# A change to a kernel

A Trainium2 kernel in raw Bass. Each change is traced through the code before it is run; then its result is given, and at the end why.

## The inputs

The reference program's inputs, by name, type and shape:

~~~text
dense_ctx: float32 [1024, 16]
ids: int32 [1024, 39]
tbl_0: float32 [125000, 16]
tbl_1: float32 [1000, 16]
tbl_2: float32 [1250, 16]
tbl_3: float32 [12500, 16]
tbl_4: float32 [1000, 16]
tbl_5: float32 [12500, 16]
tbl_6: float32 [125000, 16]
tbl_7: float32 [1000, 16]
tbl_8: float32 [125000, 16]
tbl_9: float32 [125000, 16]
tbl_10: float32 [12500, 16]
tbl_11: float32 [12500, 16]
tbl_12: float32 [1000, 16]
tbl_13: float32 [125000, 16]
tbl_14: float32 [1250, 16]
tbl_15: float32 [1250, 16]
tbl_16: float32 [12500, 16]
tbl_17: float32 [125000, 16]
tbl_18: float32 [125000, 16]
tbl_19: float32 [1250, 16]
tbl_20: float32 [1000, 16]
tbl_21: float32 [12500, 16]
tbl_22: float32 [125000, 16]
tbl_23: float32 [1250, 16]
tbl_24: float32 [12500, 16]
tbl_25: float32 [125000, 16]
tbl_26: float32 [12500, 16]
tbl_27: float32 [1000, 16]
tbl_28: float32 [1000, 16]
tbl_29: float32 [125000, 16]
tbl_30: float32 [1250, 16]
tbl_31: float32 [12500, 16]
tbl_32: float32 [125000, 16]
tbl_33: float32 [1250, 16]
tbl_34: float32 [1250, 16]
tbl_35: float32 [12500, 16]
tbl_36: float32 [1250, 16]
tbl_37: float32 [1250, 16]
tbl_38: float32 [125000, 16]
W_top1: float32 [272, 512]
b_top1: float32 [512]
W_top2: float32 [512, 256]
b_top2: float32 [256]
W_top3: float32 [256, 1]
L0_rec_W0: float32 [1521, 128]
L0_rec_W1: float32 [2496, 128]
L0_rec_W2: float32 [2496, 128]
L0_rec_b0: float32 [128]
L0_rec_b1: float32 [128]
L0_rec_b2: float32 [128]
~~~

## The kernel

This version passes the check below. Parts that the changes do not touch are left out, as marked.

~~~python
from contextlib import ExitStack
import concourse.bass as bass
from concourse import mybir
F32 = mybir.dt.float32
F32R = mybir.dt.float32r
I32 = mybir.dt.int32
U32 = mybir.dt.uint32
ALU = mybir.AluOpType
ACT = mybir.ActivationFunctionType
AX = mybir.AxisListType
P = 128
B, F, D, L = 1024, 39, 16, 128
H = L // 2
Q = H // 2
NB = B // P
DQ = 4
N = DQ * P
STEPS = B * D // N
PER_B = D // DQ
K = 3
R0 = K * F
T0 = 7
R0_LAST = 2 * F
XR = F + T0 * K - 1
XW = F + T0 * K - 2
NQ = 9
DN = 16
M1, M2 = 512, 256
KINDS = "GFGFDGFGFF" + "FGFGDFGFGF" + "FGFF"
UNITS = len(KINDS)
A_END, C_END = 10, 20
FIRST, LAST = -3, STEPS - 1
LOOP = 8
LOOPED = (1, 25)
NZ, NH, NL = 8, 4, 4
LAG_SUB = 2
def present(r, u):
    if u < A_END:
        return -1 <= r <= STEPS - 2
    if u < C_END:
        return 0 <= r <= STEPS - 1
    return -3 <= r <= STEPS - 4
def kind(r, u):
    k = KINDS[u]
    return "D" if k == "G" and r < 0 else k
ORDER = [(r, u) for r in range(FIRST, LAST + 1) for u in range(UNITS) if present(r, u)]
NUM = {ru: g for g, ru in enumerate(ORDER)}
SPLIT = [ru for ru in ORDER if kind(*ru) != "F"]
SNUM = {ru: n for n, ru in enumerate(SPLIT)}
POOL_LO = {ru: n for n, ru in enumerate(ru for ru in SPLIT if kind(*ru) == "G")}
DVE_LO = {ru: n for n, ru in enumerate(ru for ru in SPLIT if kind(*ru) == "D")}
ZU = LOOP * UNITS
SU = LOOP * sum(k != "F" for k in KINDS)
GU = LOOP * KINDS.count("G")
DU = LOOP * KINDS.count("D")
RU = LOOP * 7
def z_slot(r, u):
    return NUM[r, u] % NZ
def z_before(r, u):
    g = NUM[r, u] - NZ
    return ORDER[g] if g >= 0 else None
def ring_before(r, u, ring):
    n = SNUM[r, u] - ring
    return SPLIT[n] if n >= 0 else None
def rows0(t):
    return R0 if t < T0 - 1 else R0_LAST
def runs(units):
    found = []
    for u in units:
        if found and (len(found[-1]) == 1 or u - found[-1][-1] == found[-1][-1] - found[-1][-2]):
            found[-1].append(u)
        else:
            found.append([u])
    return found
PAIRED = [u for u in range(UNITS) if u not in (A_END - 1, A_END) and u < C_END]
SPLIT_RUNS = [runs([u for u in PAIRED if (u < A_END) == (w == 0) and KINDS[u] != "F"]) for w in range(2)]
FULL_RUNS = [runs([u for u in PAIRED if (u < A_END) == (w == 0) and KINDS[u] == "F"]) for w in range(2)]
FIRST_FIELDS = 32
def cin_tower(nc, dense, ids, tables, w_top1, b_top1, w_top2, b_top2, w_top3, w0, w1, w2, b0, b1, b2, out):
    xT = nc.dram_tensor("xT", [STEPS, XR, N], F32, kind="Internal").ap()
    w0_cols = nc.dram_tensor("w0_cols", [F, XW, L], F32, kind="Internal").ap()
    w0_rows = nc.dram_tensor("w0_rows", [XW, F, L], F32, kind="Internal").ap()
    with ExitStack() as ctx:
        def sb(name, shape, dt=F32):
            return ctx.enter_context(nc.sbuf_tensor(name, shape, dt))
        def sem(name):
            return ctx.enter_context(nc.semaphore(name))
        curY = ctx.enter_context(nc.psum_tensor("curY", [P, N], F32))
        curM = [ctx.enter_context(nc.psum_tensor(f"curM{i}", [P, N], F32)) for i in range(2)]
        h1 = ctx.enter_context(nc.psum_tensor("h1", [P, 2 * N], F32))
        h2 = ctx.enter_context(nc.psum_tensor("h2", [P, 2 * N], F32))
        xk = ctx.enter_context(nc.psum_tensor("xk", [P, N], F32))
        ident = sb("ident", [P, P])
        idx = [sb(f"idx{i}", [P, F], I32) for i in range(2)]
        emb = [sb(f"emb{i}", [P, K * F * D]) for i in range(2)]
        xc = [sb(f"xc{i}", [F, N]) for i in range(2)]
        xs = sb("xs", [P, T0 * N])
        xr = [sb(f"xr{i}", [P, NQ * N]) for i in range(2)]
        xq = [sb(f"xq{i}", [P, 2 * N]) for i in range(2)]
        z = sb("z", [P, NZ, 2 * N])
        zh = sb("zh", [P, NH, 2 * N], F32R)
        zl = sb("zl", [P, NL, 2 * N], F32R)
        direct = [sb(f"direct{i}", [P, N]) for i in range(2)]
        last = [sb(f"last{i}", [P, N]) for i in range(2)]
        zq = sb("zq", [P, 2, P, PER_B])
        zs = sb("zs", [P, 2, B])
        dT = sb("dT", [7 * DN, B])
        wC = sb("wC", [P, P])
        bias0 = sb("bias0", [P, 1])
        bias1 = sb("bias1", [P, 1])
        bias2 = sb("bias2", [P, 1])
        bt1 = sb("bt1", [P, M1 // P])
        bt2 = sb("bt2", [P, M2 // P])
        wt3 = sb("wt3", [P, M2 // P])
        nf = KINDS.count("F")
        wf = sb("wf", [P, nf, 2, L])
        wh = sb("wh", [P, UNITS - nf, 2, L], F32R)
        wl = sb("wl", [P, UNITS - nf, 2, L], F32R)
        def full_at(u):
            return KINDS[:u].count("F")
        def split_at(u):
            return u - full_at(u)
        stage0 = xs[:, 0:T0 * L].rearrange("p (t l) -> p t l", l=L)
        stage0r = xs[:, T0 * L:2 * T0 * L].rearrange("p (t l) -> p t l", l=L)
        stage1 = xr[0][:, 0:20 * L].rearrange("p (t l) -> p t l", l=L)
        stage2 = xr[1][:, 0:20 * L].rearrange("p (t l) -> p t l", l=L)
        dn = z[:, 0, 0:NB * DN].rearrange("p (j c) -> p j c", c=DN)
        dn7 = z[:, 1, 0:NB * 7 * DN].rearrange("p (j g c) -> p j g c", g=7, c=DN)
        def staged(w, u):
            stage, at = (stage1, 2 * u) if w == 0 else (stage2, 2 * (u - A_END))
            return stage[:, at:at + 2, :]
        def staged_run(w, run):
            at = run[0] - w * A_END
            step = run[1] - run[0] if len(run) > 1 else 1
            pairs = (stage1, stage2)[w].rearrange("p (u a) l -> p u a l", a=2)
            return pairs[:, at:at + step * (len(run) - 1) + 1:step, :, :]
        def rows_of(u, a):
            if u >= C_END:
                return slice(0, rows0(2 * (u - C_END) + a))
            if (u, a) == (A_END - 1, 1):
                return slice(H, P)
            if (u, a) == (A_END, 1):
                return slice(0, H)
            return slice(0, P)
        def tiles_of(u):
            return 1 if u == UNITS - 1 else 2
        SPLIT0 = [u for u in range(C_END, UNITS) if KINDS[u] != "F"]
        HI_OPS = LO_OPS = len(SPLIT_RUNS[0]) + len(SPLIT_RUNS[1]) + len(SPLIT0)
        FULL_OPS = len(FULL_RUNS[0]) + len(FULL_RUNS[1]) + 4 + UNITS - C_END - len(SPLIT0)
        def split_rows(u):
            return R0 if u >= C_END else P
        CA, CB, CC = slice(0, N), slice(N, B - P), slice(B - P, B)
# ... lines 153 to 169 left out
        w2_loaded = sem("w2_loaded")
        w0_copied = sem("w0_copied")
        w0_zeroed = sem("w0_zeroed")
        w0_loaded = sem("w0_loaded")
        w0_summed = sem("w0_summed")
        w_hi = sem("w_hi")
        w_lo = sem("w_lo")
        w_full = sem("w_full")
        emb_copied = sem("emb_copied")
        turned = sem("turned")
        xc_copied = sem("xc_copied")
        xT_written = [sem(f"xT_written{i}") for i in range(2)]
        xs_loaded = [sem(f"xs_loaded{i}") for i in range(4)]
        xr_loaded = [[sem(f"xr_loaded{i}_{k}") for k in range(3)] for i in range(2)]
        xq_loaded = [sem(f"xq_loaded{i}") for i in range(2)]
        z_ready = sem("z_ready")
        z_used = sem("z_used")
        hi_ready = sem("hi_ready")
        lo_dve = sem("lo_dve")
        lo_pool = sem("lo_pool")
        read0 = sem("read0")
        read1 = sem("read1")
        read2 = sem("read2")
        sumA = sem("sumA")
        sumB = sem("sumB")
        allA = sem("allA")
        allB = sem("allB")
# ... lines 197 to 207 left out
        def l0_bank(s):
            return curM[0] if s == 1 else curY
        def xk_bank(s):
            return {1: h2[:, 0:N], 2: h2[:, N:2 * N]}.get(s, xk[:, :])
        def top_bank(i):
            return (h1[:, 0:N], h1[:, N:2 * N], curY[:, :], xk[:, :])[i % 4]
        def end_bank(i):
            return (h1[:, 0:N], h1[:, N:2 * N], curY[:, :], xk[:, :])[i]
        def top_cols(i):
            second = 4 <= i < 8 or 10 <= i < 12 or i == 13
            return (CB, B - P - N) if second else (CA, N)
        @block.gpsimd
        def _(pool):
            def load_ids(b, slot):
                pool.dma_start(idx[slot][:, :], ids[bass.ds(b * P, P), :]).then_inc(idx_loaded[slot], 16)
            def gather(f, slot, done):
                nc.gpsimd.indirect_dma_start(
                    out=emb[slot][:, f * D:(f + 1) * D], out_offset=None, in_=tables[f],
                    in_offset=bass.IndirectOffsetOnAxis(ap=idx[slot][:, f:f + 1].bitcast(U32), axis=0),
                ).then_inc(done, 16)
            def subtract(r, u, j):
                n = split_rows(u)
                before = ring_before(r, u, NL)
                if before is not None:
                    pool.wait_ge(z_used, NUM[before] + 1 + ZU * j)
                pool.wait_ge(hi_ready, SNUM[r, u] + 1 + SU * j)
                nc.gpsimd.tensor_tensor(zl[0:n, SNUM[r, u] % NL, :], z[0:n, z_slot(r, u), :],
                                        zh[0:n, SNUM[r, u] % NH, :], ALU.subtract).then_inc(lo_pool, 1)
            def round_(r, j=0):
                b = (r + 7) // 4
                part = (r + 7) % 4
                gathers = list(range(F * part // 4, F * (part + 1) // 4)) if 1 <= r <= 24 else []
                if gathers and r == 1:
                    pool.wait_ge(gathered_first, 16 * FIRST_FIELDS)
                    pool.wait_ge(gathered[0], 16 * (F - FIRST_FIELDS) + 16 * F * j)
                    load_ids(2 + 2 * j, 0)
                if gathers and part == 0:
                    pool.wait_ge(turned, 4 * (b - 1) + 8 * j)
                    pool.nop(nofuse=True)
                spread = [u for u in range(UNITS) if present(r, u)]
                f = 0
                for n, u in enumerate(spread):
                    if kind(r, u) == "G":
                        subtract(r, u, j)
                    if gathers and n == 2 and part == 0:
                        pool.wait_ge(idx_loaded[b % 2], 16 * (b // 2) + 16 * j)
                        pool.nop(nofuse=True)
                    while f < len(gathers) and (n - 2) * len(gathers) >= f * (len(spread) - 2) and n >= 2:
                        gather(gathers[f], b % 2, gathered[b % 2])
                        f += 1
                while f < len(gathers):
                    gather(gathers[f], b % 2, gathered[b % 2])
                    f += 1
                if r == 4:
                    pool.wait_ge(gathered[1], 16 * F + 16 * F * j)
                    load_ids(3 + 2 * j, 1)
            nc.gpsimd.memset(ident[:], 1.0).then_inc(ident_zeroed, 1)
            pool.wait_ge(ident_zeroed, 1)
            nc.gpsimd.affine_select(out=ident[:], in_=ident[:], compare_op=ALU.is_equal, fill=0.0, base=0,
                                    pattern=[[-1, P]], channel_multiplier=1).then_inc(ident_ready, 1)
            pool.wait_ge(first_idx_loaded[0], 16)
            for f in range(F):
                gather(f, 0, gathered_first if f < FIRST_FIELDS else gathered[0])
            pool.wait_ge(first_idx_loaded[1], 16)
            for f in range(F):
                gather(f, 1, gathered[1])
            round_(0)
            with pool.Fori(0, 3) as j:
                for r in range(1, 1 + LOOP):
                    round_(r, j)
            for r in range(LOOPED[1], LAST + 1):
                round_(r)
        @block.sync
        def _(sp):
            def write_x(t, slot):
                to = xT[bass.ds(t, 1), :, :].rearrange("o f c -> (o f) c")
                sp.dma_start(to[0:F, :], xc[slot][:, :]).then_inc(xT_written[slot], 16)
                sp.dma_start(to[F:XR, :], xc[slot][0:XR - F, :]).then_inc(xT_written[slot], 16)
            def load_xs(t, p):
                for k in range(K if p < 3 else 2):
                    nt = 2 if p < 3 else 1
                    src = bass.AP(xT.tensor, (t * XR + k + 2 * p * K) * N, [[N, F], [K * N, nt], [1, N]])
                    sp.dma_start(xs[k * F:(k + 1) * F, 2 * p * N:(2 * p + nt) * N].rearrange("p (t c) -> p t c", c=N),
                                 src).then_inc(xs_loaded[p], 16)
            def load_xr(t, slot, k):
                for a in range(4):
                    src = bass.AP(xT.tensor, (t * XR + 12 * k + a) * N, [[0, Q], [4 * N, 3], [1, N]])
                    sp.dma_start(xr[slot][a * Q:(a + 1) * Q, 3 * k * N:3 * (k + 1) * N].rearrange("p (q c) -> p q c", c=N),
                                 src).then_inc(xr_loaded[slot][k], 16)
            def load_xq(t, slot):
                for a in range(2):
                    src = bass.AP(xT.tensor, (t * XR + 4 * NQ + a) * N, [[0, H], [(2 - a) * N, 2], [1, N]])
                    sp.dma_start(xq[slot][a * H:(a + 1) * H, :].rearrange("p (q c) -> p q c", c=N),
                                 src).then_inc(xq_loaded[slot], 16)
            def round_(r, j=0):
                t = r + 3
                if t < STEPS:
                    sp.wait_ge(xc_copied, t + 1 + LOOP * j)
                    sp.nop(nofuse=True)
                    write_x(t + LOOP * j, t % 2)
                    sp.wait_ge(xT_written[t % 2], 32 * (t // 2 + 1) + 16 * LOOP * j)
                    sp.nop(nofuse=True)
                    for p in range(4):
                        sp.wait_ge(z_ready, NUM[r - 1, C_END + p] + 1 + ZU * j)
                        sp.nop(nofuse=True)
                        load_xs(t + LOOP * j, p)
                t = r + 2
                if t < STEPS:
                    sp.wait_ge(z_ready, NUM[r, A_END] + 1 + ZU * j)
                    sp.nop(nofuse=True)
                    load_xq(t + LOOP * j, t % 2)
                    for k in range(3):
                        sp.wait_ge(z_ready, NUM[r, A_END + 3 * k + 3] + 1 + ZU * j)
                        sp.nop(nofuse=True)
                        load_xr(t + LOOP * j, t % 2, k)
# ... lines 323 to 350 left out
            with nc.allow_non_contiguous_dma(reason="a few small columns"):
                sp.dma_start(bias0[:, :], b0.rearrange("(l o) -> l o", o=1)).then_inc(small_loaded, 16)
                sp.dma_start(bias1[:, :], b1.rearrange("(l o) -> l o", o=1)).then_inc(small_loaded, 16)
                sp.dma_start(bias2[:, :], b2.rearrange("(l o) -> l o", o=1)).then_inc(small_loaded, 16)
                sp.dma_start(bt1[:, :], b_top1.rearrange("(m p) -> p m", p=P)).then_inc(small_loaded, 16)
                sp.dma_start(bt2[:, :], b_top2.rearrange("(m p) -> p m", p=P)).then_inc(small_loaded, 16)
# ... lines 357 to 360 left out
            write_x(1, 1)
            sp.wait_ge(w_hi, HI_OPS)
            sp.wait_ge(w_lo, LO_OPS)
            sp.wait_ge(w_full, FULL_OPS)
            sp.wait_ge(xT_written[0], 32)
# ... lines 366 to 368 left out
            write_x(2, 0)
            sp.wait_ge(xT_written[1], 32)
            for p in range(4):
                sp.wait_ge(z_ready, NUM[-3, C_END + p] + 1)
                load_xs(1, p)
            for k in range(3):
                load_xr(0, 0, k)
            load_xq(0, 0)
            sp.wait_ge(xT_written[0], 64)
            for p in range(4):
                sp.wait_ge(z_ready, NUM[-2, C_END + p] + 1)
                load_xs(2, p)
            for k in range(3):
                load_xr(1, 1, k)
            load_xq(1, 1)
            round_(0)
            with sp.Fori(0, 3) as j:
                for r in range(1, 1 + LOOP):
                    round_(r, j)
            for r in range(LOOPED[1], LAST + 1):
                if r == STEPS - 3:
                    sp.wait_ge(z_ready, NUM[STEPS - 4, UNITS - 1] + 1)
                    sp.dma_start(wAB, w_top1[0:2 * P, :].rearrange("(k p) m -> p k m", p=P)).then_inc(top_loaded, 16)
                    sp.dma_start(wt2, w_top2.rearrange("(k p) m -> p k m", p=P)).then_inc(top_loaded, 16)
                round_(r)
# ... lines 394 to 402 left out
        def _(dve):
            def weight_full(w, run):
                n = len(run)
                nc.vector.tensor_copy(wf[:, full_at(run[0]):full_at(run[0]) + n, :, :],
                                      staged_run(w, run)).then_inc(w_full, 1)
            def weight_lo(w, run):
                n, at = len(run), split_at(run[0])
                nc.vector.tensor_tensor(wl[:, at:at + n, :, :], staged_run(w, run), wh[:, at:at + n, :, :],
                                        ALU.subtract).then_inc(w_lo, 1)
            nc.vector.memset(stage0r[0:F, 0, :], 0.0).then_inc(w0_zeroed, 1)
            done = 0
            for w, loaded in enumerate((w1_loaded, w2_loaded)):
# ... lines 415 to 418 left out
                for a in range(2):
                    rows = rows_of(u, a)
                    nc.vector.tensor_copy(wf[rows, full_at(u), a, :], staged(w, u)[rows, a, :]).then_inc(w_full, 1)
                for run in SPLIT_RUNS[w]:
                    done += 1
                    dve.wait_ge(w_hi, done)
                    weight_lo(w, run)
            dve.wait_ge(w0_loaded, 16 * 2 * K)
            dve.wait_ge(w0_zeroed, 1)
            for u in sorted(range(C_END, UNITS), key=lambda u: KINDS[u] == "F"):
                n, t, nt = rows0(2 * (u - C_END)), 2 * (u - C_END), tiles_of(u)
                to = wf[0:n, full_at(u), 0:nt, :] if KINDS[u] == "F" else stage0[0:n, t:t + nt, :]
                nc.vector.tensor_tensor(to, stage0[0:n, t:t + nt, :], stage0r[0:n, t:t + nt, :],
                                        ALU.add).then_inc(w_full if KINDS[u] == "F" else w0_summed, 1)
            for u in range(C_END, UNITS):
                if KINDS[u] != "F":
                    done += 1
                    dve.wait_ge(w_hi, done)
                    nc.vector.tensor_tensor(wl[0:R0, split_at(u), :, :], stage0[0:R0, 2 * (u - C_END):2 * (u - C_END) + 2, :],
                                            wh[0:R0, split_at(u), :, :], ALU.subtract).then_inc(w_lo, 1)
            dve.wait_ge(dense_turned, 1)
            def z_free(r, u, j):
                before = z_before(r, u)
                if before is not None and kind(*before) == "G":
                    dve.wait_ge(lo_pool, POOL_LO[before] + 1 + GU * j)
                if before is not None and kind(*before) == "D":
                    dve.wait_ge(lo_dve, DVE_LO[before] + 1 + DU * j)
                if before is not None and kind(*before) == "F":
                    dve.wait_ge(z_used, NUM[before] + 1 + ZU * j)
            def pair(x, h, slot):
                return nc.vector.tensor_tensor(z[:, slot, :].rearrange("p (a n) -> p a n", a=2), x, h, ALU.mult)
            def product1(r, u, j):
# ... lines 451 to 454 left out
                if u < NQ:
                    if u % 3 == 0:
                        dve.wait_ge(xr_loaded[s % 2][u // 3], 64 * (s // 2 + 1) + 32 * LOOP * j)
                    x = xr[s % 2][:, u * N:(u + 1) * N].unsqueeze(1).to_broadcast([P, 2, N])
                    pair(x, h1[:, :].rearrange("p (a n) -> p a n", a=2), z_slot(r, u)).then_inc(z_ready, 1)
                else:
                    dve.wait_ge(xq_loaded[s % 2], 32 * (s // 2 + 1) + 16 * LOOP * j)
                    pair(xq[s % 2][:, :].rearrange("p (a n) -> p a n", a=2),
                         h1[:, 0:N].unsqueeze(1).to_broadcast([P, 2, N]), z_slot(r, u)).then_inc(z_ready, 1)
            def product2(r, u, j):
                s = r
                if u == A_END:
                    dve.wait_ge(read1, 7 * (s + 1) + RU * j)
                z_free(r, u, j)
                if u == A_END:
                    pair(xq[s % 2][:, :].rearrange("p (a n) -> p a n", a=2),
                         h2[:, 0:N].unsqueeze(1).to_broadcast([P, 2, N]), z_slot(r, u)).then_inc(z_ready, 1)
                else:
                    q = u - A_END - 1
                    x = xr[s % 2][:, q * N:(q + 1) * N].unsqueeze(1).to_broadcast([P, 2, N])
                    pair(x, h2[:, :].rearrange("p (a n) -> p a n", a=2), z_slot(r, u)).then_inc(z_ready, 1)
            def product0(r, u, j):
                s = r + 3
                if u == C_END:
                    dve.wait_ge(turned, s + 1 + LOOP * j)
                p = u - C_END
                each = 48 if p < 3 else 32
                dve.wait_ge(xs_loaded[p], each * (s + 1) + each * LOOP * j)
                z_free(r, u, j)
                t = 2 * (u - C_END)
                n, nt = rows0(t), tiles_of(u)
                x = xk_bank(s)[0:n, :].rearrange("p (d b) -> p b d", d=DQ).unsqueeze(1).to_broadcast([n, nt, P, DQ])
                nc.vector.tensor_tensor(
                    z[0:n, z_slot(r, u), 0:nt * N].rearrange("p (a b d) -> p a b d", a=nt, d=DQ), x,
                    xs[0:n, t * N:(t + nt) * N].rearrange("p (a b d) -> p a b d", a=nt, d=DQ),
                    ALU.mult).then_inc(z_ready, 1)
            def subtract(r, u, j):
                n = split_rows(u)
                before = ring_before(r, u, NL)
                if before is not None:
                    dve.wait_ge(z_used, NUM[before] + 1 + ZU * j)
                dve.wait_ge(hi_ready, SNUM[r, u] + 1 + SU * j)
                nc.vector.tensor_tensor(zl[0:n, SNUM[r, u] % NL, :], z[0:n, z_slot(r, u), :],
                                        zh[0:n, SNUM[r, u] % NH, :], ALU.subtract).then_inc(lo_dve, 1)
            def sum_d(src, w, s, j, done, whole, b):
                nc.vector.tensor_reduce(zq[:, w, :, s % PER_B], src[:, :].rearrange("p (b d) -> p b d", d=DQ),
                                        AX.X, ALU.add).then_inc(done, 1)
                if s % PER_B == PER_B - 1:
                    dve.wait_ge(done, s + 1 + LOOP * j)
                    nc.vector.tensor_reduce(zs[:, w, bass.ds(b * P, P)], zq[:, w, :, :], AX.X, ALU.add).then_inc(whole, 1)
            def sum_direct(s, j):
                dve.wait_ge(read0, 7 * (s + 1) + RU * j)
                dve.wait_ge(read1, 7 * (s + 1) + RU * j)
                if s >= PER_B and s % PER_B == 0:
                    dve.wait_ge(allA, s // PER_B + 2 * j)
                sum_d(direct[s % 2], 0, s, j, sumA, allA, s // PER_B + 2 * j)
            def sum_last(s, j):
                dve.wait_ge(read2, s + 1 + LOOP * j)
                if s >= PER_B and s % PER_B == 0:
                    dve.wait_ge(allB, s // PER_B + 2 * j)
                sum_d(last[s % 2], 1, s, j, sumB, allB, s // PER_B + 2 * j)
            def round_(r, j=0):
                behind = []
                for u in range(UNITS):
                    if not present(r, u):
                        continue
                    if u < A_END:
                        product1(r, u, j)
                    elif u < C_END:
                        product2(r, u, j)
                    else:
                        product0(r, u, j)
                    if u == 3 and r >= 0:
                        sum_direct(r, j)
                    if u == 13 and r >= 1:
                        sum_last(r - 1, j)
                    if NUM[r, u] >= LAG_SUB:
                        lo = ORDER[NUM[r, u] - LAG_SUB]
                        if kind(*lo) == "D":
                            subtract(*lo, j)
            for r in range(FIRST, 1):
                round_(r)
            with dve.Fori(0, 3) as j:
                for r in range(1, 1 + LOOP):
                    round_(r, j)
            for r in range(LOOPED[1], LAST):
                round_(r)
            sum_direct(LAST, 0)
            round_(LAST)
            sum_last(LAST, 0)
        @block.scalar
        def _(act):
            for w, loaded in enumerate((w1_loaded, w2_loaded)):
                act.wait_ge(loaded, 16 * 10)
                for run in SPLIT_RUNS[w]:
                    n, at = len(run), split_at(run[0])
                    nc.scalar.activation(wh[:, at:at + n, :, :], staged_run(w, run), ACT.Copy).then_inc(w_hi, 1)
            for n, u in enumerate(SPLIT0):
                act.wait_ge(w0_summed, n + 1)
                nc.scalar.activation(wh[0:R0, split_at(u), :, :], stage0[0:R0, 2 * (u - C_END):2 * (u - C_END) + 2, :],
                                     ACT.Copy).then_inc(w_hi, 1)
            act.wait_ge(dense_loaded, 16 * 5)
            nc.scalar.activation(dn7, dn.unsqueeze(2).to_broadcast([P, NB, 7, DN]), ACT.Copy).then_inc(dense_spread, 1)
            act.wait_ge(dense_turned, 1)
            nc.scalar.activation(dT[:, 0:N], curY[0:7 * DN, :], ACT.Copy).then_inc(dense_copied, 1)
            nc.scalar.activation(dT[:, N:B], curM[1][0:7 * DN, :], ACT.Copy).then_inc(dense_copied, 1)
            def hi(r, u, j):
                if kind(r, u) != "F":
                    n = split_rows(u)
                    act.wait_ge(z_ready, NUM[r, u] + 1 + ZU * j)
                    before = ring_before(r, u, NH)
                    if before is not None:
                        act.wait_ge(z_used, NUM[before] + 1 + ZU * j)
                    nc.scalar.activation(zh[0:n, SNUM[r, u] % NH, :], z[0:n, z_slot(r, u), :],
                                         ACT.Copy).then_inc(hi_ready, 1)
            def copy_first_emb():
                act.wait_ge(gathered_first, 16 * FIRST_FIELDS)
                cut = FIRST_FIELDS * D
                to = emb[0][:, F * D:].rearrange("p (k c) -> p k c", k=K - 1)
                nc.scalar.activation(to[:, :, 0:cut], emb[0][:, 0:cut].unsqueeze(1).to_broadcast([P, K - 1, cut]), ACT.Copy)
                act.wait_ge(gathered[0], 16 * (F - FIRST_FIELDS))
                nc.scalar.activation(to[:, :, cut:], emb[0][:, cut:F * D].unsqueeze(1).to_broadcast([P, K - 1, F * D - cut]),
                                     ACT.Copy).then_inc(emb_copied, 1)
            def copy_emb(b, j):
                act.wait_ge(gathered[b % 2], 16 * F * (b // 2 + 1) - 16 * FIRST_FIELDS * (b % 2 == 0) + 16 * F * j)
                nc.scalar.activation(emb[b % 2][:, F * D:].rearrange("p (k c) -> p k c", k=K - 1),
                                     emb[b % 2][:, 0:F * D].unsqueeze(1).to_broadcast([P, K - 1, F * D]),
                                     ACT.Copy).then_inc(emb_copied, 1)
            def copy_xc(t, j):
                act.wait_ge(turned, t + 1 + LOOP * j)
                if t >= 2:
                    act.wait_ge(xT_written[t % 2], 32 * (t // 2) + 16 * LOOP * j)
                nc.scalar.activation(xc[t % 2][:, :].rearrange("p (b d) -> p b d", d=DQ),
                                     xk_bank(t)[0:F, :].rearrange("p (d b) -> p b d", d=DQ), ACT.Copy).then_inc(xc_copied, 1)
            def relu(dst, src, bias, done):
                nc.scalar.activation(dst, src, ACT.Relu, bias=bias).then_inc(done, 1)
            def take(i, h, cur, bias, done, to):
                if i < 2:
                    relu(h[i * H:(i + 1) * H, 0:N], cur[0:H, :], bias[0:H, :], done)
                elif i < 6:
                    p, f = (i - 2) * Q, (i - 1) % 2 * Q
                    relu(h[p:p + Q, N:2 * N], cur[f:f + Q, :], bias[f:f + Q, :], done)
                else:
                    relu(to, cur[H:P, :], bias[H:P, :], done)
            def take0(r, i, j):
                s = r + 2
                if i == 0:
                    act.wait_ge(z_used, NUM[r - 1, UNITS - 1] + 1 + ZU * j)
                    if r >= -1:
                        act.wait_ge(z_ready, NUM[r, A_END - 1] + 1 + ZU * j)
                    if s >= 2:
                        act.wait_ge(sumA, s - 1 + LOOP * j)
                take(i, h1, l0_bank(s), bias0, read0, direct[s % 2][0:H, :])
            def take1(r, i, j):
                s = r + 1
                if i == 0:
                    act.wait_ge(z_used, NUM[r, A_END - 1] + 1 + ZU * j)
                    act.wait_ge(z_ready, NUM[r, C_END - 1 if r >= 0 else UNITS - 1] + 1 + ZU * j)
                    if s >= 2:
                        act.wait_ge(sumA, s - 1 + LOOP * j)
                take(i, h2, curM[r % 2], bias1, read1, direct[s % 2][H:P, :])
            def take2(s, j):
                act.wait_ge(z_used, NUM[s, C_END - 1] + 1 + ZU * j)
                if s >= 2:
                    act.wait_ge(sumB, s - 1 + LOOP * j)
                relu(last[s % 2][:, :], curM[(s + 1) % 2][:, :], bias2[:, :], read2)
            def round_(r, j=0):
                if r == -2:
                    for i in range(7):
                        take0(r, i, j)
                for u in range(UNITS):
                    if present(r, u):
                        hi(r, u, j)
                    if u == 0 and r >= 1:
                        take2(r - 1, j)
                    if u == 0 and r >= 1 and (r + 3) % PER_B == 0 and r <= STEPS - 4:
                        copy_emb((r + 3) // PER_B, j)
                    if u == 2 and 0 <= r <= STEPS - 4:
                        copy_xc(r + 3, j)
                    if u == A_END - 1 and r == -1:
                        for i in range(7):
                            take0(r, i, j)
                    if 11 <= u < 18 and 0 <= r <= STEPS - 3:
                        take0(r, u - 11, j)
                    if 0 <= r <= STEPS - 4 and u >= C_END:
                        for i in range(2 * (u - C_END), min(7, 2 * (u - C_END) + 2)):
                            take1(r, i, j)
                    if u == UNITS - 1 and (r == -1 or STEPS - 4 < r <= STEPS - 2):
                        for i in range(7):
                            take1(r, i, j)
            copy_first_emb()
            for t in range(3):
                copy_xc(t, 0)
            act.wait_ge(small_loaded, 16 * 6)
            for r in range(FIRST, 1):
                round_(r)
# ... lines 651 to 656 left out
            def read_top(i):
                act.wait_ge(top_done, i + 1)
                cur, cols, n = top_bank(i), *top_cols(i)
                if i < 8:
                    hid = hidB if i >= 4 else hidA
                    relu(hid[:, i % 4, 0:n], cur[:, 0:n], bt1[:, i % 4:i % 4 + 1], top_read)
                elif i < 12:
                    hid = hid2B if i >= 10 else hid2A
                    relu(hid[i % 2][:, 0:n], cur[:, 0:n], bt2[:, i % 2:i % 2 + 1], top_read)
                else:
                    to = y if i == 12 else direct[0][0:1, 0:n]
                    nc.scalar.activation(to, cur[0:1, 0:n], ACT.Copy).then_inc(top_read, 1)
            units = [u for u in range(UNITS) if present(LAST, u) and kind(LAST, u) != "F"]
            early = [u for u in units if u - A_END < NZ][:NH]
            for i in range(14):
                if i == 13:
                    act.wait_ge(sumA, STEPS - 1)
                read_top(i)
                if i >= 4 and i % 2 == 0 and (i - 4) // 2 < len(early):
# ... lines 676 to 679 left out
            for m in range(4):
                act.wait_ge(end_done, m + 1)
                relu(hidC[:, m, :], end_bank(m)[:, 0:P], bt1[:, m:m + 1], end_read)
            for m in range(2):
                act.wait_ge(end_done, 4 + m + 1)
                relu(hid2C[m], end_bank(m)[:, P:2 * P], bt2[:, m:m + 1], end_read)
            act.wait_ge(end_done, 7)
            nc.scalar.activation(direct[0][0:1, N - P:N], end_bank(2)[0:1, P:2 * P], ACT.Copy).then_inc(end_read, 1)
        @block.tensor
        def _(pe):
            def turn(t, b, j):
                ev = emb[b % 2][:, :].rearrange("p (f d) -> p d f", d=D)
                for c in range(DQ):
                    mm = nc.tensor.transpose(xk_bank(t)[0:R0, c * P:(c + 1) * P], ev[:, DQ * (t % PER_B) + c, :],
                                             ident[:, :])
                mm.then_inc(turned, 1)
            def contract(r, u, j, cur, start, stop):
                n = tiles_of(u)
                if kind(r, u) == "F":
                    pe.wait_ge(z_ready, NUM[r, u] + 1 + ZU * j)
                    order = (1, 0) if u == A_END else range(n)
                    for i, a in enumerate(order):
                        rows = rows_of(u, a)
                        mm = nc.tensor.matmul(cur[:, :], wf[rows, full_at(u), a, :],
                                              z[rows, z_slot(r, u), a * N:(a + 1) * N],
                                              start=start and i == 0, stop=stop and i == n - 1)
                else:
                    h, l, w = SNUM[r, u] % NH, SNUM[r, u] % NL, split_at(u)
                    pe.wait_ge(hi_ready, SNUM[r, u] + 1 + SU * j)
                    for a in range(n):
                        rows = rows_of(u, a)
                        cols = slice(a * N, (a + 1) * N)
                        nc.tensor.matmul(cur[:, :], wl[rows, w, a, :], zh[rows, h, cols], start=start and a == 0, stop=False)
                        nc.tensor.matmul(cur[:, :], wh[rows, w, a, :], zh[rows, h, cols], start=False, stop=False)
                    if kind(r, u) == "G":
                        pe.wait_ge(lo_pool, POOL_LO[r, u] + 1 + GU * j)
                    else:
                        pe.wait_ge(lo_dve, DVE_LO[r, u] + 1 + DU * j)
                    for a in range(n):
                        rows = rows_of(u, a)
                        mm = nc.tensor.matmul(cur[:, :], wh[rows, w, a, :], zl[rows, l, a * N:(a + 1) * N],
                                              start=False, stop=stop and a == n - 1)
                mm.then_inc(z_used, 1)
            def round_(r, j=0):
                for u in range(UNITS):
                    if not present(r, u):
                        continue
                    if u < A_END:
                        if u == 0 and r >= 1:
                            pe.wait_ge(read2, r + LOOP * j)
                        contract(r, u, j, curM[r % 2], u == 0, u == A_END - 1)
                        if u == 1 and 0 <= r <= STEPS - 4:
                            t = r + 3
                            pe.wait_ge(emb_copied, t // PER_B + 1 + 2 * j)
                            pe.wait_ge(z_ready, NUM[r - 1, UNITS - 1] + 1 + ZU * j)
                            pe.wait_ge(xc_copied, t + LOOP * j)
                            turn(t, t // PER_B, j)
                    elif u < C_END:
                        if u == A_END:
                            pe.wait_ge(read1, 7 * (r + 1) + RU * j)
                        contract(r, u, j, curM[(r + 1) % 2], u == A_END, u == C_END - 1)
                    else:
                        if u == C_END and r >= -1:
                            pe.wait_ge(read0, 7 * (r + 3) + RU * j)
                        contract(r, u, j, l0_bank(r + 3), u == C_END, u == UNITS - 1)
            pe.wait_ge(ident_ready, 1)
            pe.wait_ge(dense_spread, 1)
            for c in range(NB):
                to = curY if c < DQ else curM[1]
                mm = nc.tensor.transpose(to[0:7 * DN, c % DQ * P:(c % DQ + 1) * P],
                                         dn7[:, c, :, :].rearrange("p g c -> p (g c)"), ident[:, :])
            mm.then_inc(dense_turned, 1)
            pe.wait_ge(emb_copied, 1)
            for t in range(3):
                turn(t, 0, 0)
            pe.wait_ge(dense_copied, 2)
            pe.wait_ge(w_hi, HI_OPS)
            pe.wait_ge(w_lo, LO_OPS)
            pe.wait_ge(w_full, FULL_OPS)
            for r in range(FIRST, 1):
                round_(r)
            with pe.Fori(0, 3) as j:
                for r in range(1, 1 + LOOP):
                    round_(r, j)
            for r in range(LOOPED[1], LAST):
                round_(r)
            pe.wait_ge(top_loaded, 16 * 2)
            pe.wait_ge(read0, 7 * STEPS)
            pe.wait_ge(z_ready, NUM[LAST - 1, A_END - 1] + 1)
            pe.wait_ge(xc_copied, STEPS)
            pe.wait_ge(allA, NB - 1)
            pe.wait_ge(allB, NB - 1)
            for i in range(14):
                cur, cols, n = top_bank(i), *top_cols(i)
# ... lines 774 to 791 left out
                for q, (w, v) in enumerate(parts):
                    mm = nc.tensor.matmul(cur[0:w.shape[1], 0:n], w, v, start=i >= 8 and q == 0, stop=q == len(parts) - 1)
                mm.then_inc(top_done, 1)
            round_(LAST)
            pe.wait_ge(top_read, 14)
# ... lines 797 to 800 left out
            for m in range(4):
                mc = slice(m * P, (m + 1) * P)
                nc.tensor.matmul(end_bank(m)[:, 0:P], wAB[:, 0, mc], zs[:, 0, CC], start=False, stop=False)
            pe.wait_ge(allB, NB)
            for m in range(4):
                mc = slice(m * P, (m + 1) * P)
                nc.tensor.matmul(end_bank(m)[:, 0:P], wAB[:, 1, mc], zs[:, 1, CC], start=False, stop=True).then_inc(end_done, 1)
            for m in range(2):
                for k in range(4):
                    pe.wait_ge(end_read, k + 1)
                    mm = nc.tensor.matmul(end_bank(m)[:, P:2 * P], wt2[:, k, m * P:(m + 1) * P], hidC[:, k, :],
                                          start=k == 0, stop=k == 3)
                mm.then_inc(end_done, 1)
            for k in range(2):
                pe.wait_ge(end_read, 5 + k)
                mm = nc.tensor.matmul(end_bank(2)[0:1, P:2 * P], wt3[:, k:k + 1], hid2C[k], start=k == 0, stop=k == 1)
            mm.then_inc(end_done, 1)
_TBL = [f"tbl_{f}" for f in range(F)]
_INS = (["dense_ctx", "ids"] + _TBL + ["W_top1", "b_top1", "W_top2", "b_top2", "W_top3"]
        + ["L0_rec_W0", "L0_rec_W1", "L0_rec_W2", "L0_rec_b0", "L0_rec_b1", "L0_rec_b2"])
def kernel(**inputs):
# ... lines 822 to 827 left out
    for name in _INS:
        a = _np.ascontiguousarray(inputs[name])
        arrays[f"in_{name}_dram"] = a
        aps[name] = nc.dram_tensor(f"in_{name}_dram", a.shape, _mybir.dt.from_np(a.dtype), kind="ExternalInput").ap()
    out = nc.dram_tensor("out_0_dram", (B, 1), F32, kind="ExternalOutput").ap()
# ... lines 833 to 837 left out
~~~

## The check

Each version is built for the chip and then run in the instruction-level simulator with its race detector on. The run must end, and the outputs must be finite and agree with the reference within bounds. A version can fail by a data race, a semaphore race, a deadlock, NaN or inf, wrong values, a read of memory that it has not written, or a refusal by the build. The simulator fills memory that was never written with NaN and refuses most reads of bytes that still belong to an earlier tile.

## Change 1, to the kernel above

~~~diff
--- before.py
+++ after.py
@@ -33,7 +33,9 @@
 LOOP = 8
 LOOPED = (1, 25)
 NZ, NH, NL = 8, 4, 4
-LAG_SUB = 2
+LATE_A, LATE_C = (3, 8), (12, 15, 19)
+LATE = LATE_C + LATE_A
+LATE_FROM = 25
 def present(r, u):
     if u < A_END:
         return -1 <= r <= STEPS - 2
@@ -41,8 +43,12 @@
         return 0 <= r <= STEPS - 1
     return -3 <= r <= STEPS - 4
 def kind(r, u):
+    if (r >= LATE_FROM and u in LATE_C) or (r > LATE_FROM and u in LATE_A):
+        return "F" if u == 12 and r >= STEPS - 3 else "G"
     k = KINDS[u]
-    return "D" if k == "G" and r < 0 else k
+    return "D" if k == "G" and (r < 0 or (r == 0 and u < 16)) else k
+def lag(r):
+    return 1 if r < -1 else 2
 ORDER = [(r, u) for r in range(FIRST, LAST + 1) for u in range(UNITS) if present(r, u)]
 NUM = {ru: g for g, ru in enumerate(ORDER)}
 SPLIT = [ru for ru in ORDER if kind(*ru) != "F"]
@@ -76,6 +82,8 @@
 SPLIT_RUNS = [runs([u for u in PAIRED if (u < A_END) == (w == 0) and KINDS[u] != "F"]) for w in range(2)]
 FULL_RUNS = [runs([u for u in PAIRED if (u < A_END) == (w == 0) and KINDS[u] == "F"]) for w in range(2)]
 FIRST_FIELDS = 32
+EARLY_FIELDS, BETWEEN = 4, 26
+WARM = 28
 def cin_tower(nc, dense, ids, tables, w_top1, b_top1, w_top2, b_top2, w_top3, w0, w1, w2, b0, b1, b2, out):
     xT = nc.dram_tensor("xT", [STEPS, XR, N], F32, kind="Internal").ap()
     w0_cols = nc.dram_tensor("w0_cols", [F, XW, L], F32, kind="Internal").ap()
@@ -92,6 +100,7 @@
         xk = ctx.enter_context(nc.psum_tensor("xk", [P, N], F32))
         ident = sb("ident", [P, P])
         idx = [sb(f"idx{i}", [P, F], I32) for i in range(2)]
+        emb_at = (nc.sbuf_base + 31) // 32 * 32
         emb = [sb(f"emb{i}", [P, K * F * D]) for i in range(2)]
         xc = [sb(f"xc{i}", [F, N]) for i in range(2)]
         xs = sb("xs", [P, T0 * N])
@@ -116,6 +125,8 @@
         wf = sb("wf", [P, nf, 2, L])
         wh = sb("wh", [P, UNITS - nf, 2, L], F32R)
         wl = sb("wl", [P, UNITS - nf, 2, L], F32R)
+        wh_late = nc.alloc_sbuf_tensor_at("wh_late", [P, len(LATE), 2, L], F32R, offset=emb_at)
+        wl_late = sb("wl_late", [P, len(LATE), 2, L], F32R)
         def full_at(u):
             return KINDS[:u].count("F")
         def split_at(u):
@@ -179,6 +190,7 @@
         turned = sem("turned")
         xc_copied = sem("xc_copied")
         xT_written = [sem(f"xT_written{i}") for i in range(2)]
+        x_begun = sem("x_begun")
         xs_loaded = [sem(f"xs_loaded{i}") for i in range(4)]
         xr_loaded = [[sem(f"xr_loaded{i}_{k}") for k in range(3)] for i in range(2)]
         xq_loaded = [sem(f"xq_loaded{i}") for i in range(2)]
@@ -233,15 +245,21 @@
                 pool.wait_ge(hi_ready, SNUM[r, u] + 1 + SU * j)
                 nc.gpsimd.tensor_tensor(zl[0:n, SNUM[r, u] % NL, :], z[0:n, z_slot(r, u), :],
                                         zh[0:n, SNUM[r, u] % NH, :], ALU.subtract).then_inc(lo_pool, 1)
+            def weight_lo_late(n):
+                pool.wait_ge(w_hi, HI_OPS + n + 1)
+                nc.gpsimd.tensor_tensor(wl_late[:, n, :, :], wf[:, full_at(LATE[n]), :, :], wh_late[:, n, :, :],
+                                        ALU.subtract).then_inc(w_lo, 1)
             def round_(r, j=0):
                 b = (r + 7) // 4
                 part = (r + 7) % 4
                 gathers = list(range(F * part // 4, F * (part + 1) // 4)) if 1 <= r <= 24 else []
+                if r == 0:
+                    b, gathers = 1, list(range(BETWEEN, F))
                 if gathers and r == 1:
                     pool.wait_ge(gathered_first, 16 * FIRST_FIELDS)
                     pool.wait_ge(gathered[0], 16 * (F - FIRST_FIELDS) + 16 * F * j)
                     load_ids(2 + 2 * j, 0)
-                if gathers and part == 0:
+                if gathers and r > 0 and part == 0:
                     pool.wait_ge(turned, 4 * (b - 1) + 8 * j)
                     pool.nop(nofuse=True)
                 spread = [u for u in range(UNITS) if present(r, u)]
@@ -249,7 +267,9 @@
                 for n, u in enumerate(spread):
                     if kind(r, u) == "G":
                         subtract(r, u, j)
-                    if gathers and n == 2 and part == 0:
+                    if r == LATE_FROM and 2 <= u < 2 + len(LATE):
+                        weight_lo_late(u - 2)
+                    if gathers and r > 0 and n == 2 and part == 0:
                         pool.wait_ge(idx_loaded[b % 2], 16 * (b // 2) + 16 * j)
                         pool.nop(nofuse=True)
                     while f < len(gathers) and (n - 2) * len(gathers) >= f * (len(spread) - 2) and n >= 2:
@@ -269,7 +289,9 @@
             for f in range(F):
                 gather(f, 0, gathered_first if f < FIRST_FIELDS else gathered[0])
             pool.wait_ge(first_idx_loaded[1], 16)
-            for f in range(F):
+            for f in range(BETWEEN):
+                if f == EARLY_FIELDS:
+                    pool.wait_ge(x_begun, 1)
                 gather(f, 1, gathered[1])
             round_(0)
             with pool.Fori(0, 3) as j:
@@ -378,6 +400,7 @@
             for p in range(4):
                 sp.wait_ge(z_ready, NUM[-2, C_END + p] + 1)
                 load_xs(2, p)
+            sp.sem_inc(x_begun, 1)
             for k in range(3):
                 load_xr(1, 1, k)
             load_xq(1, 1)
@@ -528,9 +551,9 @@
                         sum_direct(r, j)
                     if u == 13 and r >= 1:
                         sum_last(r - 1, j)
-                    if NUM[r, u] >= LAG_SUB:
-                        lo = ORDER[NUM[r, u] - LAG_SUB]
-                        if kind(*lo) == "D":
+                    for back in (1, 2):
+                        lo = ORDER[NUM[r, u] - back] if NUM[r, u] >= back else None
+                        if lo is not None and lag(lo[0]) == back and kind(*lo) == "D":
                             subtract(*lo, j)
             for r in range(FIRST, 1):
                 round_(r)
@@ -613,6 +636,9 @@
                     if s >= 2:
                         act.wait_ge(sumA, s - 1 + LOOP * j)
                 take(i, h2, curM[r % 2], bias1, read1, direct[s % 2][H:P, :])
+            def weight_hi_late(n):
+                act.wait_ge(turned, STEPS - PER_B)
+                nc.scalar.activation(wh_late[:, n, :, :], wf[:, full_at(LATE[n]), :, :], ACT.Copy).then_inc(w_hi, 1)
             def take2(s, j):
                 act.wait_ge(z_used, NUM[s, C_END - 1] + 1 + ZU * j)
                 if s >= 2:
@@ -631,6 +657,8 @@
                         copy_emb((r + 3) // PER_B, j)
                     if u == 2 and 0 <= r <= STEPS - 4:
                         copy_xc(r + 3, j)
+                    if r == LATE_FROM and 2 <= u < 2 + len(LATE):
+                        weight_hi_late(u - 2)
                     if u == A_END - 1 and r == -1:
                         for i in range(7):
                             take0(r, i, j)
@@ -705,19 +733,25 @@
                                               start=start and i == 0, stop=stop and i == n - 1)
                 else:
                     h, l, w = SNUM[r, u] % NH, SNUM[r, u] % NL, split_at(u)
+                    w_low, w_high = wl, wh
+                    if KINDS[u] == "F":
+                        w, w_low, w_high = LATE.index(u), wl_late, wh_late
+                        if r <= LATE_FROM + 1:
+                            pe.wait_ge(w_hi, HI_OPS + w + 1)
+                            pe.wait_ge(w_lo, LO_OPS + w + 1)
                     pe.wait_ge(hi_ready, SNUM[r, u] + 1 + SU * j)
                     for a in range(n):
                         rows = rows_of(u, a)
                         cols = slice(a * N, (a + 1) * N)
-                        nc.tensor.matmul(cur[:, :], wl[rows, w, a, :], zh[rows, h, cols], start=start and a == 0, stop=False)
-                        nc.tensor.matmul(cur[:, :], wh[rows, w, a, :], zh[rows, h, cols], start=False, stop=False)
+                        nc.tensor.matmul(cur[:, :], w_low[rows, w, a, :], zh[rows, h, cols], start=start and a == 0, stop=False)
+                        nc.tensor.matmul(cur[:, :], w_high[rows, w, a, :], zh[rows, h, cols], start=False, stop=False)
                     if kind(r, u) == "G":
                         pe.wait_ge(lo_pool, POOL_LO[r, u] + 1 + GU * j)
                     else:
                         pe.wait_ge(lo_dve, DVE_LO[r, u] + 1 + DU * j)
                     for a in range(n):
                         rows = rows_of(u, a)
-                        mm = nc.tensor.matmul(cur[:, :], wh[rows, w, a, :], zl[rows, l, a * N:(a + 1) * N],
+                        mm = nc.tensor.matmul(cur[:, :], w_high[rows, w, a, :], zl[rows, l, a * N:(a + 1) * N],
                                               start=False, stop=stop and a == n - 1)
                 mm.then_inc(z_used, 1)
             def round_(r, j=0):
@@ -752,6 +786,8 @@
             pe.wait_ge(emb_copied, 1)
             for t in range(3):
                 turn(t, 0, 0)
+            for c in range(WARM):
+                nc.tensor.matmul(h1[:, c % DQ * P:(c % DQ + 1) * P], ident[:, :], ident[:, :], start=True, stop=True)
             pe.wait_ge(dense_copied, 2)
             pe.wait_ge(w_hi, HI_OPS)
             pe.wait_ge(w_lo, LO_OPS)
~~~

### Trace

1. Hunks in order.
 - Constants: `LAG_SUB` goes; `LATE_A`, `LATE_C`, `LATE`, `LATE_FROM = 25` come.
 - `kind` and `lag`: later rounds turn five F units into G, round 0 turns G into D for u<16, and the DVE lag is 1 for r<-1.
 - `EARLY_FIELDS`, `BETWEEN`, `WARM`.
 - `emb_at`, `wh_late` (over emb[0]) and `wl_late` (new space); semaphore `x_begun`.
 - Pool: `weight_lo_late`, 13 gathers moved into round 0, a wait on `x_begun`.
 - SP: `sem_inc(x_begun)`. DVE: the lag loop. ACT: `weight_hi_late`.
 - PE: late weights in `contract`, and 28 warm matmuls into h1.

2. Constants. STEPS = 1024*16/512 = 32, LAST = 31, PER_B = 4, UNITS = 24. KINDS has G at 0,2,5,7,11,13,16,18,21, D at 4,14, and F at the other 13. Units 12,15,19,3,8 are all F, as `KINDS[u] == "F"` in `contract` expects.

3. Do the looped rounds 1..24 still repeat with period 8? Their kinds are unchanged: the new clauses touch r>=25 or r<=0. Edge trips at r=1: `z_before(1,u)` for u<8 is (0,u+16), where G remains because only u<16 became D. For (1,0), the trip j=1 needs (8,16), and POOL_LO grows by 8*9 = 72 = GU between them. `ring_before` at r=1 reaches (0,14),(0,16),(0,18),(0,21), all split units as earlier. SU = 88 is a multiple of 4, so slots repeat. At (1,0) and (1,1) lag 2 finds (0,22) and (0,23), both F, so the loop body carries no stray subtract. Counts agree.

4. Is each D subtracted once and in order? For lo in r=-3,-2 the branch back=1 fires one unit later; for others back=2 does. (-2,21) is subtracted at (-2,22); (-1,21) at (-1,23). No unit is skipped, and the order matches DVE_LO.

5. Can round 0 lock, now that DVE waits on ACT? subtract(0,0) sits after product (0,2); hi(0,0) needs z_used of (-1,4), which is older. `copy_xc(3)` on ACT after hi(0,2) waits turned 4; PE reaches turn(3) after (0,0) and (0,1), and lo_dve for (0,0) needs only hi(0,0), already issued. subtract(0,5) at u=7 needs hi(0,5) after that copy. subtract(0,13) at u=15 needs hi(0,13), behind take0, which waits z_ready(0,9) and sumA 1, both earlier on DVE. At lag 1, subtract(-2,21) needs hi(-2,21), behind seven take0 that wait z_used(-3,23); (-3,21)'s subtract and product (-3,23) came earlier. There is no cycle in the printed code.

6. Gathers. Before round 0, fields 0..25 go to emb[1]; round 0 sets `b, gathers = 1, list(range(BETWEEN, F))`, 13 more on `gathered[1]`: 39 in all. Index slot 1 was waited for by `first_idx_loaded[1]`, and its reload at r=4 waits 16*F. copy_emb(1) at r=1 waits 16*39. The totals stand.

7. Does `pool.wait_ge(x_begun, 1)` stall what SP needs? SP increments after z_ready(-2,23). That needs gathers to emb[0], all issued earlier on Pool, and turn(0..2), with no subtract on Pool since kind is D for r<0. The wait is met.

8. emb[0] under `wh_late`: 5*2*128*4 = 5120 bytes against 1872*4 = 7488. The last batch in slot 0 is b=6, t=24..27. `act.wait_ge(turned, STEPS - PER_B)` is 28, reached by turn(27) in round 24. Gathers end at r=24 with b=7, slot 1, and copy_emb(6) precedes turn(24). So all earlier users are ordered before the write. Whether a top-layer buffer named in the left-out lines shares emb[0] is not visible; no printed line does so.

9. Is wf written before ACT and Pool read it? Units 3,8,12,15,19 lie in FULL_RUNS, full 128 rows and both tiles, and PE waits `w_full` before its rounds, hence before turn(27). Pool follows through w_hi. The chain orders both reads.

10. w_hi and w_lo after their totals: ACT alone raises w_hi past HI_OPS, Pool alone raises w_lo past LO_OPS, after DVE's increments and all early waits are behind turned 28. PE waits `LO_OPS + w + 1` at r=25 for w=0..2 and at r=26 for w=0..4; later uses follow in PE order. Pool's weight n waits on an ACT copy after hi(25,n+2); the furthest, hi(25,6), is F, and hi(25,5) needs z_used(24,21), so no cycle forms.

11. Operands: `wl_late` is a Pool tensor_tensor F32 minus F32R into F32R in SBUF, the form of the existing zl subtract; `wh_late` is an ACT Copy into F32R. GpSimd touches no PSUM here.

12. Later rounds. `z_free` picks lo_pool for the new G units by kind. (25,20) waits (25,12); Pool has all its inputs from ACT hi(25,12). In round 31 splits are 11,13,14,15,16,18,19; `early` becomes 11,13,14,15, whose ring predecessors are (30,15),(30,16),(30,18),(30,19), finished before PE's top phase. subtract(31,16) waits z_used(31,11), after the tops, and nothing in the printed tops needs it. `read_top` at i=13 waits sumA 31, and sum_direct(LAST) precedes round LAST. This closes, save lines 676 to 679, which are left out.

13. Warm matmuls write h1 columns 0..511, one bank, from ident, after `ident_ready`. ACT first writes h1 in take0 at r=-2 after z_used(-3,23), a later matmul; the tensor-engine page of the Trainium skill says matmuls complete in program order. take0 then overwrites all of h1 before DVE reads it. Do the set has_written bits harm the tops, with `start=i >= 8`? The PSUM page says a matmul without first_mm adds where the bit is set. curY and xk share that loop with bits already set by earlier PE work, so the left-out part must already deal with set bits on i%4 = 2 and 3; whether it treats h1 alike is unseen.

14. Space in bytes: ident 512, idx 320, emb 14976, xc 4096, xs 14336, xr 36864, xq 8192, z 32768, zh 16384, zl 16384, direct 4096, last 4096, zq 4096, zs 8192, dT 4096, wC 512, biases and small columns 192, wf 13312, wh 11264, wl 11264 make 205952. With wl_late 5120 the sum is 211072. The SBUF page gives about 208 KiB (about 212,800) usable, so about 1,700 remain, if the left-out lines are views.

15. Weighing: no fault found in printed lines. The riskiest access is `wh_late` over emb[0], closed by `act.wait_ge(turned, STEPS - PER_B)`. Residual doubt lies in the narrow space and in unseen aliases. The forecast is a pass.

Verdict before the run: it passes the check (chance of passing: 86 in 100).

### Result

The version read memory that it had not written, or went out of bounds.

~~~text
RuntimeError: Attempt to read data for sbuf tensor wh_late_49 (id: 38) accessed memory that's potentially conflicting with
  - emb0 (line 93, 
~~~

## Trying a fix

The message, cut after "emb0 (line 93,", refuses a read of `wh_late_49` (id 38) because its memory conflicts with `emb0`. `nc.alloc_sbuf_tensor_at("wh_late", ..., offset=emb_at)` makes a second tensor over bytes whose first owner, `emb[0]`, stays allocated in the `ExitStack`. The printed order is sound: the last batch in slot 0 is b=6, and ACT waits `turned` 28 before its copies. So the likely fault is that some of these bytes belong to `emb0` at a read through `wh_late`, not the order of the earlier users. One repair is to keep one owner for these bytes. Separate storage needs 5120 bytes where the trace counts about 1,700 left, so a view of `emb[0]` is chosen: 5*2*128 = 1280 of its 1872 elements, bitcast to `F32R`. No other printed line places a tensor by offset.

~~~diff
--- before.py
+++ after.py
@@ -101,5 +101,4 @@
         ident = sb("ident", [P, P])
         idx = [sb(f"idx{i}", [P, F], I32) for i in range(2)]
-        emb_at = (nc.sbuf_base + 31) // 32 * 32
         emb = [sb(f"emb{i}", [P, K * F * D]) for i in range(2)]
         xc = [sb(f"xc{i}", [F, N]) for i in range(2)]
@@ -126,5 +125,5 @@
         wh = sb("wh", [P, UNITS - nf, 2, L], F32R)
         wl = sb("wl", [P, UNITS - nf, 2, L], F32R)
-        wh_late = nc.alloc_sbuf_tensor_at("wh_late", [P, len(LATE), 2, L], F32R, offset=emb_at)
+        wh_late = emb[0][:, 0:len(LATE) * 2 * L].bitcast(F32R).rearrange("p (n a l) -> p n a l", a=2, l=L)
         wl_late = sb("wl_late", [P, len(LATE), 2, L], F32R)
         def full_at(u):
~~~

The view leaves `emb0` as the only tensor over its bytes, so the ownership conflict cannot arise; shapes, writers, waits and the space total stay the same. Two risks remain. The build may object to `F32R` matmul operands in a tensor that gathers also write as `F32`. A left-out top-layer view of `emb[0]` could overwrite the late weights before round 31, which would now show as wrong values or a race. A pass is still the likelier outcome. Chance of passing: 66 in 100.

The patched version was refused by the build.

~~~text
DOES NOT COMPILE: [INTERNAL_ERROR] [NCC_INLA001] Unhandled exception with message: === BIR verification failed ===
Reason: Instruction output is consumed by FP32r matmult I-8572 but is not rounded to FP32r
Instruction: I-58
Opcode: DMACopy
Instruction Source: (DMACopy: I-58)Source Kernel "kernel:"File "kernel.py",line 235
Output index: 0
Argument AP:
Access Pattern: [[1872,128],[1,16]]
Offset: 0
Memory Location: {emb0}@SB<0,17344>(128x7488)#Internal DebugInfo: <emb0||[128, 1872]>
[cut]
~~~

### A second try, on top of the first

The first try's patch fell short: whether one owner satisfies the simulator stays untested, because the build refused first. `DMACopy` I-58, a gather into `emb0` at offset 0, counts as a producer for FP32r matmult I-8572. The view put the late weights in a location that gathers and `copy_emb` write as unrounded `F32`; their finishing before round 25 does not help, and rounding them would change the embeddings. The `wh_late` line, now a view, is at fault. It needs its own `F32R` tensor: 5120 bytes, with about 1,700 left. `NL = 2` frees 2*4096 = 8192 bytes of `zl` and keeps all five late units. 88 % 2 is 0, so looped slots repeat, and `ring_before(r, u, NL)` adjusts the `z_used` waits. The printed message is cut after its access details.

~~~diff
--- before.py
+++ after.py
@@ -33,5 +33,5 @@
 LOOP = 8
 LOOPED = (1, 25)
-NZ, NH, NL = 8, 4, 4
+NZ, NH, NL = 8, 4, 2
 LATE_A, LATE_C = (3, 8), (12, 15, 19)
 LATE = LATE_C + LATE_A
@@ -125,5 +125,5 @@
         wh = sb("wh", [P, UNITS - nf, 2, L], F32R)
         wl = sb("wl", [P, UNITS - nf, 2, L], F32R)
-        wh_late = emb[0][:, 0:len(LATE) * 2 * L].bitcast(F32R).rearrange("p (n a l) -> p n a l", a=2, l=L)
+        wh_late = sb("wh_late", [P, len(LATE), 2, L], F32R)
         wl_late = sb("wl_late", [P, len(LATE), 2, L], F32R)
         def full_at(u):
~~~

Every printed write to `wh_late` is now an ACT copy into `F32R`, and no tensor shares its bytes. The total falls to 211072 - 8192 + 5120 = 208000. The new risk is a lock in the shorter ring: subtract(31,14) now waits for z_used of (31,11), after the tops, but sum_direct(LAST) and products 11 to 16 precede it and the printed tops need no later DVE work. A left-out view of `zl` remains possible; a pass is likely. Chance of passing: 84 in 100.

The patched version passed the check.

The run confirms that a separate `F32R` tensor for `wh_late` removes both refusals with all five late units kept; the patched version was not run on a chip. It cures the overlap. `zl` falls from four slots to two, so each subtract waits for a more recent `z_used` and some run-ahead is given up. `act.wait_ge(turned, STEPS - PER_B)` stays, though it no longer guards shared bytes and could be tried without.

## Why change 1 failed

The deciding rule comes from the stated check and the first message: most reads through one tensor of bytes that belong to another are refused. The first run does not print which read that was. Before the change every printed SBUF tensor came from `sb`, with bytes of its own.

The first try met a second rule, from the build: it can refuse a producer of an operand of an FP32r matmul that does not round its output to FP32r. The build named a gather whose data is dead by the time the late weights are written, so finishing earlier did not excuse it. A view of `emb[0]` therefore cannot hold these operands while the gathers write there.

The printed accesses show no fault of order in the overlap: the slot-0 gathers, `copy_emb(6)` and `turn(27)` all precede `act.wait_ge(turned, STEPS - PER_B)`. The left-out lines could hold a further view of `emb0`; no chip run is shown. The passing run does not test this order, since separate bytes would remove a fault of order as well.

The trace in hindsight. Step 8 left the deciding point open. It showed from the printed lines that the data in `emb0` was dead at `turned` 28 and that "all earlier users are ordered before the write", and left open whether a top-layer buffer shares `emb[0]`.

Step 15 named this access the riskiest and closed it with a semaphore wait, which orders only the earlier users.

Step 14's sum holds on recounting: 211072 leaves about 1,700 bytes of about 212,800, too little for a separate 5120-byte `wh_late`. By the same sum the patched version's buffers come to 211072 - 8192 + 5120 = 208000, which leaves about 4,800.

To carry over. When a change places a tensor at a fixed SBUF offset over another, check under this simulator which of the two the bytes belong to at each read, separately from the order of accesses: a correct wait does not by itself make the second name's read acceptable. Where the bytes feed an FP32r matmul, check also what else writes to that tensor: the build can refuse an unrounded write whose data is long dead.
